# Down-projection tail: four-deep residual and output buffers, deferred chunk evacuation, and re-placed final layernorm tiles

A Trainium2 kernel in raw Bass for eight cores, reviewed for correctness before it was run.

## The reference

~~~python
import numpy as np
import jax
import jax.numpy as jnp
def _softmax(x, axis=-1):
    return jax.nn.softmax(x, axis=axis)
def _gelu(x):
    return jax.nn.gelu(x, approximate=True)
def _silu(x):
    return jax.nn.silu(x)
def _sigmoid(x):
    return jax.nn.sigmoid(x)
def _layernorm(x, axis=-1, eps=1e-5):
    m = jnp.mean(x, axis=axis, keepdims=True)
    v = jnp.var(x, axis=axis, keepdims=True)
    return (x - m) / jnp.sqrt(v + eps)
def _scatter_add(tgt, idx, src, axis=0):
    return tgt.at[idx].add(src)
def _segment_sum(src, seg, n):
    return jax.ops.segment_sum(src, seg, n)
kernel_name = 'mk_seq_postln_d1_jaxref_2048_66e469'
def setup_inputs(seed: int = 0):
    np.random.seed(seed)
    _w = jnp.asarray
    def _L0_attn_setup():
        import jax, jax.numpy as jnp
        import numpy as np
        B, S, E, H, G = (2, 2048, 2048, 16, 4)
        D = E // H
        key = jax.random.key(seed)
        ks = jax.random.split(key, 7)
        scale = 1.0 / np.sqrt(E)
        x = jax.random.normal(ks[0], (B, S, E), dtype=jnp.float32)
        Wq = jax.random.normal(ks[1], (H, E, D), dtype=jnp.float32) * scale
        bq = jax.random.normal(ks[2], (H, D), dtype=jnp.float32) * 0.02
        Wk = jax.random.normal(ks[3], (G, E, D), dtype=jnp.float32) * scale
        bk = jax.random.normal(ks[4], (G, D), dtype=jnp.float32) * 0.02
        Wv = jax.random.normal(ks[5], (G, E, D), dtype=jnp.float32) * scale
        bv = jax.random.normal(ks[6], (G, D), dtype=jnp.float32) * 0.02
        return {'x': x, 'Wq': Wq, 'bq': bq, 'Wk': Wk, 'bk': bk, 'Wv': Wv, 'bv': bv}
    _L0_attn_in = _L0_attn_setup()
    def _L0_ffn_setup():
        import jax, jax.numpy as jnp
        import numpy as np
        HIDDEN = 2048
        INTER = 8192
        SCALE = 64.0
        def fwht(x):
            orig_shape = x.shape
            n = orig_shape[-1]
            x = x.reshape(-1, n)
            h = 1
            while h < n:
                x = x.reshape(-1, n // (2 * h), 2, h)
                a, b = (x[:, :, 0, :], x[:, :, 1, :])
                x = jnp.stack([a + b, a - b], axis=2).reshape(-1, n)
                h *= 2
            return (x / jnp.sqrt(jnp.asarray(n, x.dtype))).reshape(orig_shape)
        key = jax.random.key(seed)
        ks = jax.random.split(key, 8)
        inp = jax.random.normal(ks[0], (4, 2048, HIDDEN), dtype=jnp.float32)
        SU_ug = jnp.where(jax.random.bernoulli(ks[1], 0.5, (HIDDEN,)), 1.0, -1.0).astype(jnp.float32)
        SU_dp = jnp.where(jax.random.bernoulli(ks[2], 0.5, (INTER,)), 1.0, -1.0).astype(jnp.float32)
        Wscale_ug = jax.random.uniform(ks[3], (2 * INTER,), jnp.float32, 0.5, 1.5)
        Wscale_dp = jax.random.uniform(ks[4], (HIDDEN,), jnp.float32, 0.5, 1.5)
        W_up = jax.random.normal(ks[5], (INTER, HIDDEN), dtype=jnp.float32) * 0.02
        W_gate = jax.random.normal(ks[6], (INTER, HIDDEN), dtype=jnp.float32) * 0.02
        W_down = jax.random.normal(ks[7], (HIDDEN, INTER), dtype=jnp.float32) * 0.02
        return {'input': inp, 'SU_ug': SU_ug, 'SU_dp': SU_dp, 'Wscale_ug': Wscale_ug, 'Wscale_dp': Wscale_dp, 'W_up': W_up, 'W_gate': W_gate, 'W_down': W_down}
    _L0_ffn_in = _L0_ffn_setup()
    _d = {
        "L0_attn_x": _L0_attn_in["x"],
        "L0_attn_Wq": _L0_attn_in["Wq"],
        "L0_attn_bq": _L0_attn_in["bq"],
        "L0_attn_Wk": _L0_attn_in["Wk"],
        "L0_attn_bk": _L0_attn_in["bk"],
        "L0_attn_Wv": _L0_attn_in["Wv"],
        "L0_attn_bv": _L0_attn_in["bv"],
        "L0_ffn_SU_ug": _L0_ffn_in["SU_ug"],
        "L0_ffn_SU_dp": _L0_ffn_in["SU_dp"],
        "L0_ffn_Wscale_ug": _L0_ffn_in["Wscale_ug"],
        "L0_ffn_Wscale_dp": _L0_ffn_in["Wscale_dp"],
        "L0_ffn_W_up": _L0_ffn_in["W_up"],
        "L0_ffn_W_gate": _L0_ffn_in["W_gate"],
        "L0_ffn_W_down": _L0_ffn_in["W_down"],
    }
    _x0 = _d["L0_attn_x"]
    _d["L0_attn_x"] = jax.random.normal(jax.random.fold_in(jax.random.key(seed), 1), (2, 4096, 2048), dtype=_x0.dtype)
    del _x0
    return _d
def reference(L0_attn_x, L0_attn_Wq, L0_attn_bq, L0_attn_Wk, L0_attn_bk, L0_attn_Wv, L0_attn_bv, L0_ffn_SU_ug, L0_ffn_SU_dp, L0_ffn_Wscale_ug, L0_ffn_Wscale_dp, L0_ffn_W_up, L0_ffn_W_gate, L0_ffn_W_down):
    def _L0_attn_ref(x, Wq, bq, Wk, bk, Wv, bv):
        import jax, jax.numpy as jnp
        import numpy as np
        B, S, E, H, G = (2, 2048, 2048, 16, 4)
        D = E // H
        h, e, d = Wq.shape
        g = Wk.shape[0]
        per = h // g
        s = x.shape[1]
        q = jnp.einsum('bse,hed->bhsd', x, Wq) + bq[None, :, None, :]
        kg = jnp.einsum('bse,ged->bgsd', x, Wk) + bk[None, :, None, :]
        vg = jnp.einsum('bse,ged->bgsd', x, Wv) + bv[None, :, None, :]
        k = jnp.repeat(kg, per, axis=1)
        v = jnp.repeat(vg, per, axis=1)
        scores = jnp.einsum('bhqd,bhkd->bhqk', q, k) * (1.0 / np.sqrt(d))
        causal = jnp.triu(jnp.ones((s, s), dtype=bool), k=1)
        scores = jnp.where(causal[None, None, :, :], -jnp.inf, scores)
        attn = jax.nn.softmax(scores, axis=-1)
        out = jnp.einsum('bhqk,bhkd->bhqd', attn, v)
        return out.transpose(0, 2, 1, 3).reshape(x.shape[0], s, h * d)
    def _L0_ffn_ref(input, SU_ug, SU_dp, Wscale_ug, Wscale_dp, W_up, W_gate, W_down):
        import jax, jax.numpy as jnp
        import numpy as np
        HIDDEN = 2048
        INTER = 8192
        SCALE = 64.0
        def fwht(x):
            orig_shape = x.shape
            n = orig_shape[-1]
            x = x.reshape(-1, n)
            h = 1
            while h < n:
                x = x.reshape(-1, n // (2 * h), 2, h)
                a, b = (x[:, :, 0, :], x[:, :, 1, :])
                x = jnp.stack([a + b, a - b], axis=2).reshape(-1, n)
                h *= 2
            return (x / jnp.sqrt(jnp.asarray(n, x.dtype))).reshape(orig_shape)
        n = SU_ug.shape[0]
        x = input.reshape(-1, n)
        x = fwht(x * SU_ug) / SCALE
        x_up = x @ W_up.T * (Wscale_ug[:INTER] * SCALE)
        x_gate = x @ W_gate.T * (Wscale_ug[INTER:] * SCALE)
        x = jax.nn.silu(x_gate) * x_up
        x = fwht(x * SU_dp) / SCALE
        x = x @ W_down.T * (Wscale_dp * SCALE)
        return x.reshape(input.shape)
    x = L0_attn_x
    x = _layernorm(x + _L0_attn_ref(x, L0_attn_Wq, L0_attn_bq, L0_attn_Wk, L0_attn_bk, L0_attn_Wv, L0_attn_bv), axis=-1)
    x = _layernorm(x + _L0_ffn_ref(x, L0_ffn_SU_ug, L0_ffn_SU_dp, L0_ffn_Wscale_ug, L0_ffn_Wscale_dp, L0_ffn_W_up, L0_ffn_W_gate, L0_ffn_W_down), axis=-1)
    return x
~~~

## The kernel before

This version passed the check below.

Parts that the change does not touch are left out, as marked.

~~~python
import math
from collections import defaultdict, deque
from contextlib import ExitStack
import numpy as np
import concourse.bass as bass
import concourse.mybir as mybir
from concourse.bass_utils import run_bass_kernel_spmd
F32 = mybir.dt.float32
BF16 = mybir.dt.bfloat16
AF = mybir.ActivationFunctionType
ALU = mybir.AluOpType
B, S, E, H, G, D = 2, 4096, 2048, 16, 4, 128
INTER = 8192
T = 1024
HT = 512
KC = E // 128
IC = INTER // 128
NBLK = S // 512
NT = T // 128
VW = 130
CEXP = 30.0
EPS = 1e-5
INV_SQRT_D = 1.0 / math.sqrt(D)
C64R2 = 64.0 * math.sqrt(2.0)
K1 = 1024
O_KT = 0
O_V = 32 * K1
O_XS = O_V + 32 * 4 * VW * 2
O_WQ = O_XS + 48 * K1
O_HSU = O_WQ + 8 * K1
O_BV = O_HSU + 4 * K1
assert O_BV + 2 * K1 <= 128 * K1
O_XQ = 128 * K1
O_UN = 152 * K1
O_T2 = 160 * K1
ARENA = 192 * K1
O_E = O_XS
O_Q = O_E + 12 * K1
O_XR = O_Q + 6 * K1
O_HB = O_XR + 12 * K1
O_HT = O_HB + 2 * K1
O_F1 = O_HT + 2 * K1
O_NM = O_F1 + 4 * K1
O_DG = O_NM + 2 * K1
assert O_DG + 4 * K1 <= O_WQ
O_WD = [O_T2, O_T2 + 8 * K1, O_XQ, O_XQ + 8 * K1, O_XQ + 16 * K1, O_T2 + 16 * K1]
O_WROW = O_T2 + 24 * K1
O_HR = O_UN
O_H2 = O_UN + 4 * K1
CH_W = [256, 512, 512, 512, 256]
CH_E = [0, 256, 768, 1280, 1792]
CH_P = [0, 4, 12, 20, 28]
NPIECE = 32
def hadamard(n):
    h = np.array([[1.0]])
    while h.shape[0] < n:
        h = np.block([[h, h], [h, -h]])
    return h
class Prog:
# ... lines 60 to 62 left out
    def sem(self, *names):
        for name in names:
            self.h[name] = self.stack.enter_context(self.nc.semaphore(name))
# ... lines 66 to 79 left out
def build_nc():
    nc = bass.Bass("TRN2", target_bir_lowering=False)
    def din(name, shape):
        return nc.dram_tensor(name, shape, F32, kind="ExternalInput")
    xkv = din("xkv", [NBLK, 128, KC * 512])
    xq = din("xq", [KC, 128, T])
    xtok = din("xtok", [H, 128, T])
    WqT = din("WqT", [H, 128, KC * 128])
    WkT = din("WkT", [128, KC * 512])
    WvT = din("WvT", [128, KC * 512])
    bq_col = din("bq_col", [128, H])
    bk_col = din("bk_col", [128, G])
    bv_row = din("bv_row", [128, G * D])
    WupT = din("WupT", [IC, 128, KC * 128])
    WgateT = din("WgateT", [IC, 128, KC * 128])
    WdownP = din("WdownP", [NPIECE, 128, 4096])
    su_ug = din("su_ug", [128, KC])
    su_dp = din("su_dp", [128, IC])
    ws_up = din("ws_up", [128, IC])
    ws_gate = din("ws_gate", [128, IC])
    ws_dp = din("ws_dp", [128, E])
    mask_in = din("mask_in", [128, 128])
    h128_in = din("h128_in", [128, 128])
    st1_in = din("st1_in", [128, 128])
    st2_in = din("st2_in", [128, 128])
    ident_in = din("ident_in", [128, 128])
    out = nc.dram_tensor("out", [NT, 128, E], F32, kind="ExternalOutput")
    scr_h1 = nc.dram_tensor("scr_h1", [NT, 128, E], F32, kind="Internal")
    scr_h2 = nc.dram_tensor("scr_h2", [NT, 128, E], F32, kind="Internal")
    with ExitStack() as stack:
        e = stack.enter_context
        p = Prog(nc, stack)
        p.sem("pe", "dv", "ac", "pl", "cst", "cw", "xq")
        p.sem(*[f"xk{i}" for i in range(3)], *[f"x0{i}" for i in range(8)],
              *[f"x1{i}" for i in range(4)], *[f"wk{i}" for i in range(8)],
              *[f"wv{i}" for i in range(8)], "wq0", "wq1",
              *[f"xr{i}" for i in range(3)], *[f"hs{i}" for i in range(3)],
              *[f"f1{i}" for i in range(4)], *[f"ug{i}" for i in range(3)],
              *[f"b1{i}" for i in range(4)], *[f"wd{i}" for i in range(6)], "wrow",
              *[f"hr{i}" for i in range(3)], *[f"h2s{i}" for i in range(3)],
              *[f"fe{i}" for i in range(NT)], *[f"o{i}" for i in range(NT)])
        AR = e(nc.sbuf_tensor("AR", [128, ARENA // 2], BF16))
        PS = e(nc.psum_tensor("PS", [128, 4096], F32))
        def vb(off, n):
            return AR[:, off // 2: off // 2 + n]
        def vf(off, n):
            return AR[:, off // 2: off // 2 + 2 * n].bitcast(F32)
        def bank(b, lo=0, hi=512):
            return PS[:, b * 512 + lo: b * 512 + hi]
        def sb(name, n, dt=F32):
            return e(nc.sbuf_tensor(name, [128, n], dt))
        maskb, h128, st1, st2, ident = (sb(n, 128, BF16) for n in (
            "maskb", "h128", "st1", "st2", "ident"))
        ones_f = sb("ones_f", 128)
        a_b = sb("a_b", T)
        stat = sb("stat", NT * H * 6)
        mv = sb("mv", NT * 2)
        a_col, lncol = sb("a_col", NT), sb("lncol", NT)
        rcp = sb("rcp", 4)
        mv2, r2, nmr2 = sb("mv2", NT * 2), sb("r2", NT), sb("nmr2", NT)
        wmt = sb("wmt", KC * 128, BF16)
        bqc, bkc = sb("bqc", H), sb("bkc", G)
        suug, sudp = sb("suug", KC), sb("sudp", IC)
        wsup, wsgt = sb("wsup", IC), sb("wsgt", IC)
        scombo, sgate = sb("scombo", IC), sb("sgate", IC)
        hs_sc = sb("hs_sc", KC)
        negc, epsc = sb("negc", 1), sb("epsc", 1)
        sy, gp, pe, dv, ac = nc.sync, nc.gpsimd, nc.tensor, nc.vector, nc.scalar
        def mm(o, lhsT, rhs, start, stop):
            return pe.matmul(o, lhsT, rhs, start=start, stop=stop, skip_group_check=True)
        KT = [vb(O_KT + g * 8 * K1, S) for g in range(G)]
        V = [vb(O_V + t * 4 * VW * 2, 4 * VW) for t in range(S // 128)]
        vall = vb(O_V, (S // 128) * 4 * VW)
        xs = [vb(O_XS + i * 16 * K1, KC * 512) for i in range(3)]
        wk_sb, wv_sb = vb(O_T2, KC * 512), vb(O_T2 + 16 * K1, KC * 512)
        bvr = vf(O_BV, G * D)
        xqb = vb(O_XQ, KC * T)
        wq_sb = [vb(O_WQ + i * 4 * K1, KC * 128) for i in range(2)]
        hsu = [vb(O_HSU + c * 256, 128) for c in range(KC)]
        wm = [wmt[:, j * 128:(j + 1) * 128] for j in range(KC)]
        eb = [vb(O_E + i * 2 * K1, 1024) for i in range(6)]
        Qs = [vb(O_Q + i * 2 * K1, T) for i in range(3)]
        xr = [vf(O_XR + i * 4 * K1, T) for i in range(3)]
        hb = [vb(O_HB + i * K1, HT) for i in range(2)]
        hT = [vb(O_HT + i * K1, HT) for i in range(2)]
        f1s = [vb(O_F1 + i * K1, HT) for i in range(4)]
        nmb = vb(O_NM, T)
        dg = [vf(O_DG + i * 2 * K1, HT) for i in range(2)]
        t2 = [vb(O_T2 + h * 16 * K1, KC * HT) for h in range(2)]
        bt = [vb(h * 64 * K1, IC * HT) for h in range(2)]
        wup = [vb(O_XQ + i * 8 * K1, KC * 128) for i in range(3)]
        wgt = [vb(O_XQ + i * 8 * K1 + 4 * K1, KC * 128) for i in range(3)]
        gsl = [vb(O_UN + i * K1, HT) for i in range(2)]
        av = [vb(O_UN + 2 * K1 + i * K1, HT) for i in range(2)]
        b1 = [vb(O_UN + 4 * K1 + i * K1, HT) for i in range(4)]
        for dst, src in [(bkc[:, :], bk_col), (bvr, bv_row), (bqc[:, :], bq_col),
                         (suug[:, :], su_ug), (sudp[:, :], su_dp), (wsup[:, :], ws_up),
                         (wsgt[:, :], ws_gate)]:
            cst = p.inc(sy.dma_start(dst, src[:, :]), "cst", 16)
        def piece(dst, src, q, parts, name):
            n = KC * 512 // parts
            return p.inc(gp.dma_start(dst[:, q * n:(q + 1) * n], src[:, q * n:(q + 1) * n]),
                         f"{name}{q}", 16)
        x_tok = [None] * NBLK
        x0, x1, wkt, wvt = [], [], [], []
        for q in range(8):
            x0.append(piece(xs[0], xkv[0], q, 8, "x0"))
            wkt.append(piece(wk_sb, WkT, q, 8, "wk"))
            wvt.append(piece(wv_sb, WvT, q, 8, "wv"))
        for q in range(4):
            x1.append(piece(xs[1], xkv[1], q, 4, "x1"))
        def x_load(b, free):
            p.w(gp, free)
            x_tok[b] = p.inc(gp.dma_start(xs[b % 3], xkv[b][:, :]), f"xk{b % 3}", 16)
        x_load(2, None)
        for dst, src in [(maskb, mask_in), (h128, h128_in), (st1, st1_in), (st2, st2_in),
                         (ident, ident_in)]:
            cw = p.inc(gp.dma_start(dst[:, :], src[:, :]), "cw", 16)
        dv.memset(ones_f[:, :], 1.0)
        dv.memset(negc[:, :], -CEXP)
        p.inc(dv.memset(epsc[:, :], EPS), "dv")
        vones = p.inc(dv.memset(vall.rearrange("p (n c) -> p n c", c=VW)[:, :, D:D + 1], 1.0),
                      "dv")
        supad = a_b[:, 0:512].bitcast(BF16)
        z0 = p.inc(dv.memset(supad, 0.0), "dv")
        made = {}
        def small_constants():
            p.w(dv, cst)
            p.inc(dv.tensor_scalar(sgate[:, :], wsgt[:, :], C64R2, None, ALU.mult), "dv")
            t = p.inc(dv.tensor_scalar(scombo[:, :], wsup[:, :], C64R2 * C64R2, None,
                                       ALU.mult), "dv")
            p.w(dv, t, z0)
            p.inc(dv.tensor_tensor(scombo[:, :], scombo[:, :], sudp[:, :], ALU.mult), "dv")
            for h in range(8):
                made["sup"] = p.inc(dv.tensor_copy(
                    supad[:, h * 128 + h * 16: h * 128 + h * 16 + 16], suug[:, :]), "dv")
            p.w(dv, cw)
            for c in range(KC):
                made["hsu"] = p.inc(dv.tensor_scalar(hsu[c], h128[:, :], suug[:, c:c + 1], None,
                                                     ALU.mult), "dv")
        free = [None] * 8
        kv_n = [0]
        def evac_k(bk, tok, g, b):
            p.w(ac, cst, tok)
            free[bk] = p.inc(ac.activation(KT[g][:, b * 512:(b + 1) * 512], bank(bk),
                                           AF.Identity, bias=bkc[:, g:g + 1], scale=1.0), "ac")
        def evac_v(bk, tok, t_):
            p.w(dv, cst, tok)
            free[bk] = p.inc(dv.tensor_tensor(
                V[t_].rearrange("p (g c) -> p g c", c=VW)[:, :, 0:D],
                bank(bk).rearrange("p (g d) -> p g d", d=D),
                bvr.rearrange("p (g d) -> p g d", d=D), ALU.add), "dv")
        def k_mm(bk, g, x, kc):
            return mm(bank(bk), wk_sb[:, kc * 512 + g * 128: kc * 512 + (g + 1) * 128],
# ... lines 234 to 237 left out
        for b in range(NBLK):
            x = xs[b % 3]
            if b < 2:
# ... lines 241 to 243 left out
                for q in range(parts):
                    lo, hi = per * q, per * (q + 1)
                    p.w(pe, toks[q], *(wkt[lo // 2:(hi + 1) // 2]))
                    for g in range(4):
                        p.w(pe, free[g])
                        for kc in range(lo, hi):
                            last[g] = k_mm(g, g, x, kc)
                        if q == parts - 1:
                            evac_k(g, p.inc(last[g], "pe"), g, b)
                    p.w(pe, *(wvt[lo // 2:(hi + 1) // 2]))
                    for tt in range(4):
                        p.w(pe, free[4 + tt])
                        for kc in range(lo, hi):
                            last[tt] = v_mm(4 + tt, tt, x, kc)
                        if q == parts - 1:
                            ptok = p.inc(last[tt], "pe")
                            evac_v(4 + tt, ptok, b * 4 + tt)
            else:
                p.w(pe, x_tok[b])
                for g in range(4):
# ... lines 264 to 269 left out
                for tt in range(4):
# ... lines 271 to 273 left out
                    for kc in range(KC):
                        inst = v_mm(bk, tt, x, kc)
                    ptok = p.inc(inst, "pe")
                    evac_v(bk, ptok, b * 4 + tt)
            if b + 3 < NBLK:
                x_load(b + 3, ptok)
            if b == 2:
                small_constants()
# ... lines 282 to 284 left out
            if b == 4:
# ... lines 286 to 294 left out
                for j in range(KC):
                    wm_tok = p.inc(dv.tensor_scalar(wm[j], st1[:, :], hs_sc[:, j:j + 1], None,
                                                    ALU.mult), "dv")
        hsu_tok = made["hsu"]
        kv_done = ptok
        kv_ac, kv_dv = ("ac", p.n["ac"]), ("dv", p.n["dv"])
        wq_tok, wq_free = [None] * H, [None, None]
# ... lines 302 to 305 left out
        def q_mm(bk, h, hf, kc):
            if kc == 0:
                p.w(pe, xq_tok, wq_tok[h], free[bk])
            return mm(bank(bk), wq_sb[h % 2][:, kc * 128:(kc + 1) * 128],
                      xqb[:, kc * T + hf * HT: kc * T + hf * HT + HT], kc == 0, kc == KC - 1)
        def q_evac(bk, h, hf, tok):
            p.w(dv, tok, cst)
            free[bk] = q_tok[h][hf] = p.inc(dv.tensor_scalar(
                Qs[h % 3][:, hf * HT:(hf + 1) * HT], bank(bk), bqc[:, h:h + 1], None,
                ALU.add), "dv")
            if hf == 1:
                wq_free[h % 2] = tok
# ... lines 318 to 320 left out
        def xr_load(h):
            p.w(sy, kv_done)
            if h >= 3:
                p.w(sy, *xr_free[h - 3])
            xr_tok[h] = p.inc(sy.dma_start(xr[h % 3], xtok[h][:, :]), f"xr{h % 3}", 16)
        for h in range(3):
            xr_load(h)
# ... lines 328 to 335 left out
        for n, (h, hf) in enumerate(halves):
            np_ = 8 if hf == 0 else 16
            for P in range(np_):
                r = P - 8 * hf
                steps.append((n, h, hf, P, r, max(0, 64 * r), P == 0, P == np_ - 1))
        NS = len(steps)
        LO = 3
# ... lines 343 to 346 left out
        due = defaultdict(list)
        items, fast = deque(), deque()
        h1_half, hb_tok, hT_tok = {}, {}, {}
        state = {"cur": None, "budget": 0.0, "n": 0}
        mask2 = maskb[:, :].rearrange("p (k j) -> p k j", k=2)
        o_off = [0, 256, 512, 768]
        def emit_S(i):
# ... lines 354 to 357 left out
            if i >= 2:
                p.w(pe, e_tok[i - 2][0])
            else:
                p.w(pe, kv_ac, kv_dv)
            for k2 in range(2):
# ... lines 363 to 454 left out
        def norm_cols(hf):
# ... lines 456 to 468 left out
            for q in range(4):
                state["dgm", hf] = p.inc(dv.tensor_scalar(
                    dg[0][:, q * 128:(q + 1) * 128], ident[:, :],
                    mv[:, 8 * hf + 2 * q: 8 * hf + 2 * q + 1], -1.0, ALU.mult, ALU.mult), "dv")
            p.w(dv, state["acol", hf], state.get("dg1"))
            for q in range(4):
                state["dga", hf] = p.inc(dv.tensor_scalar(
                    dg[1][:, q * 128:(q + 1) * 128], ident[:, :],
                    a_col[:, 4 * hf + q:4 * hf + q + 1], None, ALU.mult), "dv")
        def row_mm(hf, which, bk):
            p.w(pe, state[("dgm", "dga")[which], hf], free[bk])
            return mm(bank(bk), ones_f[:, :], dg[which], True, True)
        def row_mean(hf, bk, tok):
            state["dg0"] = tok
            p.w(dv, tok)
            free[bk] = state["nm", hf] = p.inc(dv.tensor_copy(
                nmb[:, hf * HT:(hf + 1) * HT], bank(bk)), "dv")
        def row_scale(hf, bk, tok):
            state["dg1"] = tok
            p.w(dv, tok, hs_pe)
            free[bk] = state["a", hf] = p.inc(dv.tensor_copy(
                a_b[:, hf * HT:(hf + 1) * HT], bank(bk)), "dv")
        t2_tok = [[None] * KC for _ in range(2)]
        def st1_mm(hf, j, bk):
            p.w(pe, f1_tok[2 * hf], f1_tok[2 * hf + 1], state["nm", hf], wm_tok, free[bk])
            mm(bank(bk), st1[:, :], t2[hf][:, j * HT:(j + 1) * HT], True, False)
            return mm(bank(bk), wm[j], nmb[:, hf * HT:(hf + 1) * HT], False, True)
        def st1_evac(hf, j, bk, tok):
            p.w(dv, tok, state["a", hf])
            free[bk] = t2_tok[hf][j] = p.inc(dv.tensor_tensor(
                t2[hf][:, j * HT:(j + 1) * HT], bank(bk), a_b[:, hf * HT:(hf + 1) * HT],
                ALU.mult), "dv")
        def add_item(ready, cost, mms, done, first=False):
            (fast if first else items).append((ready, cost, mms, done))
        def q_item(h, hf, ready):
            add_item(ready, 1.0, [lambda bk, kc=kc: q_mm(bk, h, hf, kc) for kc in range(KC)],
                     lambda bk, tok: q_done(bk, h, hf, tok))
        def q_done(bk, h, hf, tok):
            q_evac(bk, h, hf, tok)
            if hf == 1 and h + 2 < H:
                wq_load(h + 2)
            if hf == 1 and h == H - 1:
                for c in range(3):
                    ug_load(c)
        def run_items(i, quota):
            state["i"] = i
            state["budget"] = min(state["budget"] + quota, 4.0)
            while state["budget"] >= 1.0:
                if state["cur"] is None:
                    line = next((x for x in (fast, items) if x and x[0][0] <= i), None)
                    if line is None:
                        return
                    state["cur"] = [line.popleft(), 0, 6 + state["n"] % 2]
                    state["n"] += 1
                (ready, cost, mms, done), k, bk = state["cur"]
                inst = mms[k](bk)
                state["budget"] -= cost
                if k + 1 == len(mms):
                    state["cur"] = None
                    done(bk, p.inc(inst, "pe"))
                else:
                    state["cur"][1] += 1
        first_step = {}
        for i, s_ in enumerate(steps):
            first_step.setdefault((s_[1], s_[2]), i)
        for h in range(1, H):
            for hf in range(2):
                q_item(h, hf, first_step[(max(h - 2, 0), 0)])
        ug_tok, ug_free = [None] * IC, [None] * 3
        def ug_load(c):
            p.w(gp, ug_free[c % 3], ("pe", p.n["pe"]) if c < 3 else None)
            p.inc(gp.dma_start(wup[c % 3], WupT[c][:, :]), f"ug{c % 3}", 16)
            ug_tok[c] = p.inc(gp.dma_start(wgt[c % 3], WgateT[c][:, :]), f"ug{c % 3}", 16)
# ... lines 542 to 552 left out
        def norm_A():
# ... lines 554 to 558 left out
            for j in range(KC):
                add_item(lastA + 12 + j // 2, 2.0, [lambda bk, j=j: st1_mm(0, j, bk)],
                         lambda bk, t_, j=j: st1_evac(0, j, bk, t_))
        due[lastA + LO + 4].append(norm_A)
        for i in range(NS + LO):
            if i < NS:
# ... lines 565 to 577 left out
            if i < NS:
                emit_mask(i)
        while items or fast or state["cur"]:
            run_items(10 ** 9, 4.0)
        assert not due
# ... lines 583 to 592 left out
        b1_tok = [None] * 4
        pend = deque()
        seen = defaultdict(int)
        nB = len(halves) - 1
        insert = defaultdict(list)
        def one(bk, f_mms, f_done):
            for f_mm in f_mms:
                inst = f_mm(bk)
            f_done(bk, p.inc(inst, "pe"))
        insert[(0, 8)].append(lambda: one(
            6, [lambda bk, q=q: tr_mm(nB, q, bk) for q in range(4)],
            lambda bk, t_: (tr_evac(nB, bk, t_), norm_cols(1))))
        insert[(0, 16)].append(lambda: one(7, [lambda bk: f1_mm(nB, 15, bk)],
                                           lambda bk, t_: f1_evac(nB, 15, 1, bk, t_)))
        insert[(1, 0)].append(lambda: one(6, [lambda bk: row_mm(1, 0, bk)],
                                          lambda bk, t_: row_mean(1, bk, t_)))
        insert[(1, 4)].append(lambda: one(7, [lambda bk: row_mm(1, 1, bk)],
                                          lambda bk, t_: row_scale(1, bk, t_)))
        for j in range(KC):
            k = 16 + 4 * j
            insert[(1 + min(k // 32, 1), k % 32 if k < 64 else 31)].append(
                lambda j=j: one(6 + j % 2, [lambda bk: st1_mm(1, j, bk)],
                                lambda bk, t_: st1_evac(1, j, bk, t_)))
        def stage1(u, c, hf, tok):
# ... lines 617 to 620 left out
            av_free[k] = t_
            s_ = 2 * hf + c % 2
            p.w(dv, t_, b1_free[s_])
            free[bk] = t_ = p.inc(dv.tensor_copy(b1[s_], bank(bk)), "dv")
            p.w(sy, t_)
            if u < 4:
                p.w(sy, att_pe, *xr_free[15], *xr_free[14], *xr_free[13])
            for g in range(2):
                b1_free[s_] = b1_tok[s_] = p.inc(sy.dma_start(
                    bt[hf][g * 64 + c: g * 64 + c + 1, :].rearrange("a (j t) -> a j t", j=IC),
                    b1[s_][g * 64:(g + 1) * 64, :]), f"b1{s_}", 16)
        wd_tok, wd_free = [None] * NPIECE, [None] * NPIECE
        wd = [vb(O_WD[k % 6], 4096) for k in range(NPIECE)]
        def wd_load(k, *toks):
            p.w(gp, *toks, wd_free[k - 6] if k >= 6 else None)
            wd_tok[k] = p.inc(gp.dma_start(wd[k], WdownP[k][:, :]), f"wd{k % 6}", 16)
        for u, (c, hf) in enumerate(order):
# ... lines 638 to 640 left out
            for kc in range(KC):
# ... lines 642 to 645 left out
                inst = mm(bank(k), wup[r][:, kc * 128:(kc + 1) * 128],
                          t2[hf][:, kc * HT:(kc + 1) * HT], kc == 0, kc == KC - 1)
            up_tok = p.inc(inst, "pe")
            if pend:
                stage1(*pend.popleft())
            p.w(pe, free[2 + k])
            for kc in range(KC):
                for fn in insert.pop((u, 16 + kc), []):
                    fn()
                inst = mm(bank(2 + k), wgt[r][:, kc * 128:(kc + 1) * 128],
                          t2[hf][:, kc * HT:(kc + 1) * HT], kc == 0, kc == KC - 1)
            gt = p.inc(inst, "pe")
            seen[c] += 1
            if seen[c] == 2:
                ug_free[r] = gt
                if c + 3 < IC:
                    ug_load(c + 3)
            if (c, hf) == (IC - 1, 0):
                t2A_done = gt
            p.w(ac, gt, gsl_free[k])
            at = p.inc(ac.activation(gsl[k], bank(2 + k), AF.Silu, bias=0.0,
                                     scale=sgate[:, c:c + 1]), "ac")
            free[2 + k] = at
            p.w(dv, at, up_tok, av_free[k])
            t_ = p.inc(dv.scalar_tensor_tensor(av[k], bank(k), scombo[:, c:c + 1], gsl[k],
                                               ALU.mult, ALU.mult), "dv")
            free[k] = gsl_free[k] = t_
            pend.append((u, c, hf, t_))
            if u == len(order) - 2:
                wd_load(0, t2A_done)
                wd_load(1, t2A_done)
        stage1(*pend.popleft())
        assert not insert
        ffn_pe = gt
        for k in range(2, 6):
            wd_load(k, ffn_pe)
        end_ffn = [("dv", p.n["dv"]), ("pe", p.n["pe"]), ("ac", p.n["ac"]), *b1_tok]
        wrow = vf(O_WROW, E)
        p.w(sy, ffn_pe)
        wrow_tok = p.inc(sy.dma_start(wrow, ws_dp[:, :]), "wrow", 16)
        hr = [vf(O_HR, HT), vf(O_HR + 2 * K1, HT), a_b[:, 0:HT]]
        h2 = [vf(O_H2, HT), vf(O_H2 + 2 * K1, HT), a_b[:, HT:T]]
        outs = [(c, t) for c in range(5) for t in range(NT)]
        hr_tok, hr_free, h2_free = [None] * len(outs), [None] * 3, [[], [], []]
        acc_free = list(free)
        def hr_load(k):
            c, t = outs[k]
            p.w(sy, *(end_ffn if k < 3 else []), hr_free[k % 3],
                *[(f"hs{i}", p.n[f"hs{i}"]) for i in range(3)])
            hr_tok[k] = p.inc(sy.dma_start(
                hr[k % 3][:, 0:CH_W[c]], scr_h1[t][:, CH_E[c]:CH_E[c] + CH_W[c]]),
                f"hr{k % 3}", 16)
        for k in range(3):
            hr_load(k)
        def bts(hf, j, lo=0, hi=HT):
            return bt[hf][:, j * HT + lo: j * HT + hi]
        n2 = [0]
        def second(hf, j):
            bk = 4 + n2[0] % 4
            n2[0] += 1
            p.w(pe, b1_tok[2 * hf], b1_tok[2 * hf + 1], acc_free[bk])
            t_ = p.inc(mm(bank(bk), st2[:, :], bts(hf, j), True, True), "pe")
            if n2[0] % 2:
                p.w(dv, t_)
                acc_free[bk] = p.inc(dv.tensor_copy(bts(hf, j), bank(bk)), "dv")
            else:
                p.w(ac, t_)
                acc_free[bk] = p.inc(ac.copy(bts(hf, j), bank(bk)), "ac")
            return acc_free[bk]
        def wd_part(c, f):
            w = CH_W[c]
            k = CH_P[c] + f * w // 4096
            lo = f * w % 4096
            return k, wd[k][:, lo:lo + w]
        def acc_of(c, t):
            if c == 0:
                return t // 2, 256 * (t % 2)
            if c == 4:
                return 4 + t % 4, 0
            return (t + 4) % 8, 0
        def down_mm(c, t, f):
            bk, lo = acc_of(c, t)
            k, wpart = wd_part(c, f)
            p.w(pe, wd_tok[k])
            if f == 0:
                p.w(pe, acc_free[bk])
            return mm(bank(bk, lo, lo + CH_W[c]), bts(t // 4, f, (t % 4) * 128,
                                                      (t % 4 + 1) * 128), wpart,
                      f == 0 and lo == 0, f == IC - 1)
        st_pieces = 8
        def h2_stats(t, c, tile, tok):
            p.w(dv, tok)
            for i in range(CH_W[c] // 256):
                o_ = (t * st_pieces + CH_E[c] // 256 + i) * 6
                t_ = p.inc(dv.bn_stats(stat[:, o_:o_ + 6], tile[:, i * 256:(i + 1) * 256]), "dv")
            return t_
        def h2_make(k, dst, tok):
            c, t = outs[k]
            w = CH_W[c]
            bk, lo = acc_of(c, t)
            p.w(dv, tok, wrow_tok)
            t_ = p.inc(dv.tensor_tensor(dst, bank(bk, lo, lo + w), wrow[:, CH_E[c]:CH_E[c] + w],
                                        ALU.mult), "dv")
            acc_free[bk] = t_
            p.w(dv, t_, hr_tok[k])
            t_ = p.inc(dv.scalar_tensor_tensor(dst, hr[k % 3][:, 0:w], a_col[:, t:t + 1], dst,
                                               ALU.mult, ALU.add), "dv")
            hr_free[k % 3] = t_
            if k + 3 < len(outs):
                hr_load(k + 3)
            return t_
        def down_out(k, tok):
            c, t = outs[k]
            dst = h2[k % 3][:, 0:CH_W[c]]
            p.w(dv, *h2_free[k % 3])
            t_ = h2_make(k, dst, tok)
            p.w(sy, t_)
            st = p.inc(sy.dma_start(scr_h2[t][:, CH_E[c]:CH_E[c] + CH_W[c]], dst),
                       f"h2s{k % 3}", 16)
            h2_free[k % 3] = [st, h2_stats(t, c, dst, t_)]
        LAG2, SKEW = 3, 16
        ev = [[None] * IC, [None] * IC]
        pieces_loaded = 6
        def group(c, g, f):
            nonlocal pieces_loaded
            if c == 0:
                p.w(pe, ev[g][f])
            for t in range(4 * g, 4 * g + 4):
                inst = down_mm(c, t, f)
                if f == IC - 1 and (c > 0 or t % 2):
                    ptok = p.inc(inst, "pe")
                    for t_ in ((t,), (t - 1, t))[c == 0]:
                        down_out(NT * c + t_, ptok)
            k, _ = wd_part(c, f)
            if g == 1 and (f + 1) * CH_W[c] % 4096 == 0:
                wd_free[k] = ptok if f == IC - 1 else p.inc(inst, "pe")
                if k + 6 < NPIECE:
                    wd_load(k + 6)
        for c in range(4):
            lag = LAG2 if c == 0 else 0
            for i in range(IC + SKEW + lag):
                if c == 0:
                    for hf in range(2):
                        if 0 <= i - SKEW * hf < IC:
                            ev[hf][i - SKEW * hf] = second(hf, i - SKEW * hf)
                for g in range(2):
                    f = i - lag - SKEW * g
                    if 0 <= f < IC:
                        group(c, g, f)
        stores = [(f"h2s{i}", p.n[f"h2s{i}"]) for i in range(3)]
        fb = [vf(O_WD[2], E), vf(O_WD[3], E), vf(O_WD[2], E), vf(O_WD[3], E),
              *[vf(i * 8 * K1, E) for i in range(4)]]
        fe_tok, o_tok2 = [None] * NT, [None] * NT
        fb_ready = [wd_free[26], wd_free[27]] + [None] * 6
        W3 = CH_E[4]
        def fetch(t):
            p.w(sy, fb_ready[t], *stores)
            fe_tok[t] = p.inc(sy.dma_start(fb[t][:, 0:W3], scr_h2[t][:, 0:W3]), f"fe{t}", 16)
        def final(t, tok):
            F = fb[t]
            p.w(dv, fb_ready[t])
            h2t = h2_make(NT * 4 + t, F[:, W3:E], tok)
            s_ = h2_stats(t, 4, F[:, W3:E], h2t)
            p.w(dv, s_)
            o_ = t * st_pieces * 6
            t_ = p.inc(dv.bn_aggr(mv2[:, 2 * t:2 * t + 2], stat[:, o_:o_ + st_pieces * 6]), "dv")
            p.w(ac, t_)
            l_ = p.inc(ac.activation(r2[:, t:t + 1], mv2[:, 2 * t + 1:2 * t + 2], AF.Ln,
                                     bias=epsc[:, 0:1], scale=1.0), "ac")
            p.w(ac, l_)
            r_ = p.inc(ac.activation(r2[:, t:t + 1], r2[:, t:t + 1], AF.Exp, scale=-0.5), "ac")
            p.w(dv, r_)
            n_ = p.inc(dv.scalar_tensor_tensor(nmr2[:, t:t + 1], mv2[:, 2 * t:2 * t + 1], -1.0,
                                               r2[:, t:t + 1], ALU.mult, ALU.mult), "dv")
            p.w(ac, n_, fe_tok[t], h2t)
            lo = p.inc(ac.activation(F[:, 0:896], F[:, 0:896], AF.Identity,
                                     bias=nmr2[:, t:t + 1], scale=r2[:, t:t + 1]), "ac")
            p.w(dv, n_, fe_tok[t])
            hi = p.inc(dv.tensor_scalar(F[:, 896:E], F[:, 896:E], r2[:, t:t + 1],
                                        nmr2[:, t:t + 1], ALU.mult, ALU.add), "dv")
            p.w(sy, hi)
            p.inc(sy.dma_start(out[t][:, 896:E], F[:, 896:E]), f"o{t}", 16)
            p.w(sy, lo)
            o_tok2[t] = p.inc(sy.dma_start(out[t][:, 0:896], F[:, 0:896]), f"o{t}", 16)
        fetch(0)
        fetch(1)
        for t in range(NT):
            for f in range(IC):
                inst = down_mm(4, t, f)
            tok = p.inc(inst, "pe")
            if t == 3:
                for q in range(4, NT):
                    fb_ready[q] = tok
                    fetch(q)
            final(t, tok)
            if t + 2 < 4:
                fb_ready[t + 2] = o_tok2[t]
                fetch(t + 2)
        p.w(sy, *o_tok2)
    return nc
def _prep_host(inputs):
    x = np.ascontiguousarray(np.asarray(inputs["L0_attn_x"]), dtype=np.float32)
    Wq = np.asarray(inputs["L0_attn_Wq"], np.float32)
    bq = np.asarray(inputs["L0_attn_bq"], np.float32)
    Wk = np.asarray(inputs["L0_attn_Wk"], np.float32)
    bk = np.asarray(inputs["L0_attn_bk"], np.float32)
    Wv = np.asarray(inputs["L0_attn_Wv"], np.float32)
    bv = np.asarray(inputs["L0_attn_bv"], np.float32)
    su_ug = np.asarray(inputs["L0_ffn_SU_ug"], np.float32)
    su_dp = np.asarray(inputs["L0_ffn_SU_dp"], np.float32)
    ws_ug = np.asarray(inputs["L0_ffn_Wscale_ug"], np.float32)
    ws_dp = np.asarray(inputs["L0_ffn_Wscale_dp"], np.float32)
    W_up = np.asarray(inputs["L0_ffn_W_up"], np.float32)
    W_gate = np.asarray(inputs["L0_ffn_W_gate"], np.float32)
    W_down = np.asarray(inputs["L0_ffn_W_down"], np.float32)
    xT = np.ascontiguousarray(x.transpose(0, 2, 1))
    WqT = np.ascontiguousarray(
        Wq.transpose(1, 0, 2).reshape(E, H * D)
        .reshape(16, 128, 16, 128).transpose(2, 1, 0, 3).reshape(H, 128, KC * 128))
    def kv_rows(w):
        return np.ascontiguousarray(
            w.transpose(1, 0, 2).reshape(KC, 128, G * D).transpose(1, 0, 2)
            .reshape(128, KC * G * D))
    def ug_rows(w):
        return np.ascontiguousarray(
            w.T.reshape(16, 8, 16, INTER).transpose(2, 1, 0, 3).reshape(E, INTER)
            .reshape(16, 128, 64, 128).transpose(2, 1, 0, 3).reshape(IC, 128, KC * 128))
    wd = W_down.T.reshape(64, 2, 64, E).transpose(2, 1, 0, 3).reshape(IC, 128, E)
    WdownP = np.ascontiguousarray(np.concatenate([
        wd[:, :, e0:e0 + w].reshape(IC * w // 4096, 4096 // w, 128, w).transpose(0, 2, 1, 3)
        .reshape(IC * w // 4096, 128, 4096) for e0, w in zip(CH_E, CH_W)]))
    def cols(v, n):
        return np.ascontiguousarray(v.reshape(n, 128).T)
# ... lines 879 to 894 left out
    for core in range(8):
# ... lines 896 to 901 left out
        m.update(xkv=xkv[b], mask_in=mask,
                 xq=np.ascontiguousarray(xT[b][:, c::4].reshape(KC, 128, T)),
                 xtok=np.ascontiguousarray(
                     x[b][c::4].reshape(NT, 128, H, D).transpose(2, 1, 0, 3)
                     .reshape(H, 128, T)))
        in_maps.append(m)
    return in_maps
def _assemble(results):
# ... lines 910 to 914 left out
def kernel(**inputs):
    in_maps = _prep_host(inputs)
    nc = build_nc()
    res = run_bass_kernel_spmd(nc, in_maps, core_ids=list(range(8)))
    return _assemble(res.results)
~~~

## The change

The change smooths the end of the kernel. Chunk evacuations go into a `late` queue and are emitted at most one per step inside the chunk loop, so VectorE work spreads under the matmuls that follow. The residual and h2 buffers become four deep by reusing `a_b` and `wmt`, and all eight residual pieces of the last chunk are loaded ahead into `hr4`. The last 256 columns of the scale row are copied to `wr4`, so that the `wrow` area can serve as a final tile and four scratch fetches can start before the last chunk ends.

~~~diff
--- before.py
+++ after.py
@@ -115,9 +115,10 @@
               *[f"wv{i}" for i in range(8)], "wq0", "wq1",
               *[f"xr{i}" for i in range(3)], *[f"hs{i}" for i in range(3)],
               *[f"f1{i}" for i in range(4)], *[f"ug{i}" for i in range(3)],
               *[f"b1{i}" for i in range(4)], *[f"wd{i}" for i in range(6)], "wrow",
-              *[f"hr{i}" for i in range(3)], *[f"h2s{i}" for i in range(3)],
+              *[f"hr{i}" for i in range(4)], *[f"h2s{i}" for i in range(4)],
+              *[f"hq{i}" for i in range(NT)],
               *[f"fe{i}" for i in range(NT)], *[f"o{i}" for i in range(NT)])
         AR = e(nc.sbuf_tensor("AR", [128, ARENA // 2], BF16))
         PS = e(nc.psum_tensor("PS", [128, 4096], F32))
         def vb(off, n):
@@ -137,8 +138,9 @@
         a_col, lncol = sb("a_col", NT), sb("lncol", NT)
         rcp = sb("rcp", 4)
         mv2, r2, nmr2 = sb("mv2", NT * 2), sb("r2", NT), sb("nmr2", NT)
         wmt = sb("wmt", KC * 128, BF16)
+        wr4 = sb("wr4", CH_W[4])
         bqc, bkc = sb("bqc", H), sb("bkc", G)
         suug, sudp = sb("suug", KC), sb("sudp", IC)
         wsup, wsgt = sb("wsup", IC), sb("wsgt", IC)
         scombo, sgate = sb("scombo", IC), sb("sgate", IC)
@@ -682,21 +684,23 @@
         end_ffn = [("dv", p.n["dv"]), ("pe", p.n["pe"]), ("ac", p.n["ac"]), *b1_tok]
         wrow = vf(O_WROW, E)
         p.w(sy, ffn_pe)
         wrow_tok = p.inc(sy.dma_start(wrow, ws_dp[:, :]), "wrow", 16)
-        hr = [vf(O_HR, HT), vf(O_HR + 2 * K1, HT), a_b[:, 0:HT]]
-        h2 = [vf(O_H2, HT), vf(O_H2 + 2 * K1, HT), a_b[:, HT:T]]
+        wmf = wmt[:, :].bitcast(F32)
+        hr = [vf(O_UN + i * 2 * K1, HT) for i in range(4)]
+        hr4 = [vf(O_UN + t * K1, CH_W[4]) for t in range(NT)]
+        h2 = [a_b[:, 0:HT], a_b[:, HT:T], wmf[:, 0:HT], wmf[:, HT:T]]
         outs = [(c, t) for c in range(5) for t in range(NT)]
-        hr_tok, hr_free, h2_free = [None] * len(outs), [None] * 3, [[], [], []]
+        hr_tok, hr_free, h2_free = [None] * len(outs), [None] * 4, [[], [], [], []]
         acc_free = list(free)
         def hr_load(k):
             c, t = outs[k]
-            p.w(sy, *(end_ffn if k < 3 else []), hr_free[k % 3],
+            dst, name = (hr[k % 4][:, 0:CH_W[c]], f"hr{k % 4}") if c < 4 else (hr4[t], f"hq{t}")
+            p.w(sy, *(end_ffn if k < 4 else []), hr_free[k % 4 if c < 4 else t // 2],
                 *[(f"hs{i}", p.n[f"hs{i}"]) for i in range(3)])
-            hr_tok[k] = p.inc(sy.dma_start(
-                hr[k % 3][:, 0:CH_W[c]], scr_h1[t][:, CH_E[c]:CH_E[c] + CH_W[c]]),
-                f"hr{k % 3}", 16)
-        for k in range(3):
+            hr_tok[k] = p.inc(sy.dma_start(dst, scr_h1[t][:, CH_E[c]:CH_E[c] + CH_W[c]]),
+                              name, 16)
+        for k in range(4):
             hr_load(k)
         def bts(hf, j, lo=0, hi=HT):
             return bt[hf][:, j * HT + lo: j * HT + hi]
         n2 = [0]
@@ -743,40 +747,41 @@
             c, t = outs[k]
             w = CH_W[c]
             bk, lo = acc_of(c, t)
             p.w(dv, tok, wrow_tok)
-            t_ = p.inc(dv.tensor_tensor(dst, bank(bk, lo, lo + w), wrow[:, CH_E[c]:CH_E[c] + w],
-                                        ALU.mult), "dv")
+            row = wrow[:, CH_E[c]:CH_E[c] + w] if c < 4 else wr4[:, :]
+            t_ = p.inc(dv.tensor_tensor(dst, bank(bk, lo, lo + w), row, ALU.mult), "dv")
             acc_free[bk] = t_
             p.w(dv, t_, hr_tok[k])
-            t_ = p.inc(dv.scalar_tensor_tensor(dst, hr[k % 3][:, 0:w], a_col[:, t:t + 1], dst,
+            res = hr[k % 4][:, 0:w] if c < 4 else hr4[t]
+            t_ = p.inc(dv.scalar_tensor_tensor(dst, res, a_col[:, t:t + 1], dst,
                                                ALU.mult, ALU.add), "dv")
-            hr_free[k % 3] = t_
-            if k + 3 < len(outs):
-                hr_load(k + 3)
+            if c < 4:
+                hr_free[k % 4] = t_
+            if k + 4 < 4 * NT:
+                hr_load(k + 4)
             return t_
         def down_out(k, tok):
             c, t = outs[k]
-            dst = h2[k % 3][:, 0:CH_W[c]]
-            p.w(dv, *h2_free[k % 3])
+            dst = h2[k % 4][:, 0:CH_W[c]]
+            p.w(dv, *h2_free[k % 4])
             t_ = h2_make(k, dst, tok)
             p.w(sy, t_)
             st = p.inc(sy.dma_start(scr_h2[t][:, CH_E[c]:CH_E[c] + CH_W[c]], dst),
-                       f"h2s{k % 3}", 16)
-            h2_free[k % 3] = [st, h2_stats(t, c, dst, t_)]
+                       f"h2s{k % 4}", 16)
+            h2_free[k % 4] = [st, h2_stats(t, c, dst, t_)]
         LAG2, SKEW = 3, 16
         ev = [[None] * IC, [None] * IC]
-        pieces_loaded = 6
+        late = deque()
         def group(c, g, f):
-            nonlocal pieces_loaded
             if c == 0:
                 p.w(pe, ev[g][f])
             for t in range(4 * g, 4 * g + 4):
                 inst = down_mm(c, t, f)
                 if f == IC - 1 and (c > 0 or t % 2):
                     ptok = p.inc(inst, "pe")
                     for t_ in ((t,), (t - 1, t))[c == 0]:
-                        down_out(NT * c + t_, ptok)
+                        late.append((NT * c + t_, ptok))
             k, _ = wd_part(c, f)
             if g == 1 and (f + 1) * CH_W[c] % 4096 == 0:
                 wd_free[k] = ptok if f == IC - 1 else p.inc(inst, "pe")
                 if k + 6 < NPIECE:
@@ -791,22 +796,31 @@
                 for g in range(2):
                     f = i - lag - SKEW * g
                     if 0 <= f < IC:
                         group(c, g, f)
-        stores = [(f"h2s{i}", p.n[f"h2s{i}"]) for i in range(3)]
-        fb = [vf(O_WD[2], E), vf(O_WD[3], E), vf(O_WD[2], E), vf(O_WD[3], E),
-              *[vf(i * 8 * K1, E) for i in range(4)]]
+                if late and (c > 0 or i % 3 == 0):
+                    down_out(*late.popleft())
+        while late:
+            down_out(*late.popleft())
+        for t in range(NT):
+            hr_load(4 * NT + t)
+        stores = [(f"h2s{i}", p.n[f"h2s{i}"]) for i in range(4)]
+        fb = [(vf(o_, T), vf(o_ + 4 * K1, T)) for o_ in (O_WD[2], O_WD[3], O_WROW)] + \
+            [(a_b[:, :], wmf)]
+        fb += [fb[0], fb[1], fb[2], (vf(0, T), vf(4 * K1, T))]
         fe_tok, o_tok2 = [None] * NT, [None] * NT
-        fb_ready = [wd_free[26], wd_free[27]] + [None] * 6
         W3 = CH_E[4]
-        def fetch(t):
-            p.w(sy, fb_ready[t], *stores)
-            fe_tok[t] = p.inc(sy.dma_start(fb[t][:, 0:W3], scr_h2[t][:, 0:W3]), f"fe{t}", 16)
-        def final(t, tok):
-            F = fb[t]
-            p.w(dv, fb_ready[t])
-            h2t = h2_make(NT * 4 + t, F[:, W3:E], tok)
-            s_ = h2_stats(t, 4, F[:, W3:E], h2t)
+        def fetch(t, *ready):
+            p.w(sy, *ready, *stores)
+            p.inc(sy.dma_start(fb[t][0], scr_h2[t][:, 0:T]), f"fe{t}", 16)
+            fe_tok[t] = p.inc(sy.dma_start(fb[t][1][:, 0:W3 - T], scr_h2[t][:, T:W3]),
+                              f"fe{t}", 16)
+        def final(t, tok, *ready):
+            lo_, hi_ = fb[t]
+            new = hi_[:, W3 - T:]
+            p.w(dv, *ready)
+            h2t = h2_make(NT * 4 + t, new, tok)
+            s_ = h2_stats(t, 4, new, h2t)
             p.w(dv, s_)
             o_ = t * st_pieces * 6
             t_ = p.inc(dv.bn_aggr(mv2[:, 2 * t:2 * t + 2], stat[:, o_:o_ + st_pieces * 6]), "dv")
             p.w(ac, t_)
@@ -816,32 +830,35 @@
             r_ = p.inc(ac.activation(r2[:, t:t + 1], r2[:, t:t + 1], AF.Exp, scale=-0.5), "ac")
             p.w(dv, r_)
             n_ = p.inc(dv.scalar_tensor_tensor(nmr2[:, t:t + 1], mv2[:, 2 * t:2 * t + 1], -1.0,
                                                r2[:, t:t + 1], ALU.mult, ALU.mult), "dv")
-            p.w(ac, n_, fe_tok[t], h2t)
-            lo = p.inc(ac.activation(F[:, 0:896], F[:, 0:896], AF.Identity,
-                                     bias=nmr2[:, t:t + 1], scale=r2[:, t:t + 1]), "ac")
+            p.w(ac, n_, fe_tok[t])
+            lo = p.inc(ac.activation(lo_, lo_, AF.Identity, bias=nmr2[:, t:t + 1],
+                                     scale=r2[:, t:t + 1]), "ac")
             p.w(dv, n_, fe_tok[t])
-            hi = p.inc(dv.tensor_scalar(F[:, 896:E], F[:, 896:E], r2[:, t:t + 1],
-                                        nmr2[:, t:t + 1], ALU.mult, ALU.add), "dv")
+            hi = p.inc(dv.tensor_scalar(hi_, hi_, r2[:, t:t + 1], nmr2[:, t:t + 1], ALU.mult,
+                                        ALU.add), "dv")
             p.w(sy, hi)
-            p.inc(sy.dma_start(out[t][:, 896:E], F[:, 896:E]), f"o{t}", 16)
+            p.inc(sy.dma_start(out[t][:, T:E], hi_), f"o{t}", 16)
             p.w(sy, lo)
-            o_tok2[t] = p.inc(sy.dma_start(out[t][:, 0:896], F[:, 0:896]), f"o{t}", 16)
-        fetch(0)
-        fetch(1)
+            o_tok2[t] = p.inc(sy.dma_start(out[t][:, 0:T], lo_), f"o{t}", 16)
+        p.w(dv, wrow_tok)
+        row_end = p.inc(dv.tensor_copy(wr4[:, :], wrow[:, W3:E]), "dv")
+        ready = [wd_free[26], wd_free[27], row_end, None, None, None, None, None]
+        for t in range(4):
+            fetch(t, ready[t])
         for t in range(NT):
             for f in range(IC):
                 inst = down_mm(4, t, f)
             tok = p.inc(inst, "pe")
             if t == 3:
-                for q in range(4, NT):
-                    fb_ready[q] = tok
-                    fetch(q)
-            final(t, tok)
-            if t + 2 < 4:
-                fb_ready[t + 2] = o_tok2[t]
-                fetch(t + 2)
+                fetch(7, tok)
+                ready[7] = tok
+            p.w(dv, *stores) if t == 3 else None
+            final(t, tok, ready[t])
+            if t < 3:
+                ready[t + 4] = o_tok2[t]
+                fetch(t + 4, o_tok2[t])
         p.w(sy, *o_tok2)
     return nc
 def _prep_host(inputs):
     x = np.ascontiguousarray(np.asarray(inputs["L0_attn_x"]), dtype=np.float32)
~~~

## The check

The check is the build for the chip, then a run in the instruction-level simulator with its race detector on. The run must end, and the outputs must be finite and agree with the reference within bounds. The ways it can end:

A. it passes
B. a data race: two accesses to the same memory (SBUF, PSUM or DRAM) that nothing orders, a PSUM bank conflict among them
C. a semaphore race: a wait that different increments can meet, or an increment or clear that is not ordered with a wait and can change what the wait sees
D. deadlock or hang: instructions wait on each other for ever, whether the build finds the cycle, the simulator stops, or the run times out
E. NaN or inf turns up in an output or on the way
F. wrong values: finite, but they differ from the reference by more than the check allows
G. a read of memory that was never written or still holds another tile's data, or an access out of bounds
H. the build refuses the kernel: no space, an operand or instruction that the hardware rules do not allow, or a check of the builder such as low-precision accumulation
I. the chip stops the program with an error

## The review, before the run

**Deferred evacuation against PSUM reuse.** `down_mm` reads `acc_free[bk]` when it is emitted, so a late `down_out` could leave a stale token.
- c=0: group 0 ends at i=66. Outputs 0–3 pop at 66, 69, 72 and 75. Group 1 ends at i=82, and outputs 4–7 pop at c=1, i=0..3.
- Banks 0–3 are next started by c=1, g=1 at i=16, after all eight pops.
- c=1..3: outputs for t=0..3 (banks 4–7) pop at i=63..66, before the next chunk's i=0. Outputs for t=4..7 pop at i=79 and the next i=0..2, before i=16.
- c=4 uses banks 4–7, freed by k=24..27. Safe.

**`hr` and `hr4`.** The first four loads wait on `end_ffn`, which covers `gsl`, `av` and `b1`. `hr_load(k + 4)` follows `hr_free[k % 4]`. `hr4[t]` lies in `hr[t//2]`, and its load waits for that slot's k=28..31 reader, emitted after the drain. Safe.

**`h2` in `a_b` and `wmf`.** The last PE reads of `wm` come before the PE token that VectorE waits on. Reuse waits for both the store and the statistics (`h2_free`). Safe.

**Final tiles.**
- fb[0] and fb[1] are weight slots 2 and 3, holding pieces 26 and 27. Pieces 28–31 use slots 4, 5, 0 and 1.
- fb[2] waits `row_end` on the sync queue. fb[3] follows it there, so the VectorE statistics reads are covered too, and `stores` covers the DMA reads.
- fb[4..6] wait `o_tok2`, at 32. fb[7] waits for PE to finish t=3, the last reader of `bt[0]`. Safe.

**Semaphores and deadlock.** There are about 96 semaphores. `fe{t}` takes two DMAs, and the only wait is for 32. `hq{t}` is used once each. Every token waited on is emitted earlier, so no cycle exists.

**Space.** The named tensors sum to about 212,456 bytes per partition with `wr4`, against about 208 KiB usable by the Trainium skill's SBUF page. Tight, but it fits with small padding.

**Indices.** W3−T is 768, and `hi_[:, 768:]` is 256 wide, matching `CH_W[4]`. The output halves split at 1024. Values are right if accesses are ordered.

**`wr4`, the least trusted place.** The writer is `row_end = p.inc(dv.tensor_copy(wr4[:, :], wrow[:, W3:E]), "dv")`. The next VectorE compute instruction is the first one of `final(0)`: `dv.tensor_tensor(dst, bank(bk, lo, lo + w), row, ALU.mult)` with `row = wr4[:, :]`.

The waits between them are `p.w(dv, *ready)` with `ready[0] = wd_free[26]`, a PE token, then `p.w(dv, tok, wrow_tok)`, a PE token and the older row DMA. The PE token comes from matmuls that wait on `wd_tok[28..31]` and on `acc_free[4]` from k=24. None of these depends on `row_end`.

`row_end` is waited on only by the sync queue in `fetch(2, ...)` and by VectorE in `final(2)`. The first VectorE wait that covers it is `p.w(dv, t_, hr_tok[k])`, one instruction too late.

So the read-after-write rests on VectorE program order alone. The Trainium skill's VectorE page says that the drain between operations does not make this safe without a semaphore. Everywhere else visible, the kernel waits on its own engine: `p.w(dv, t, z0)`, `p.w(dv, s_)`, `p.w(ac, l_)`, and `state["a", hf]` in `st1_evac`.

Time may not separate the pair either. Three to four leftover `down_out` calls of roughly 2 µs each keep VectorE busy for about as long as the 64 matmuls of t=0. The copy and the multiply may then run back to back. Waiting on `row_end` before `final(0)` would close it.

A pass needs the detector to accept same-engine order for a read after a write.

A 0.22, B 0.66, C 0.02, D 0.01, E 0.01, F 0.02, G 0.01, H 0.04, I 0.01

Forecast: B.

## The result

The version failed with a data race.

~~~text
RaceCondition: Single-core race (core 0)
READ(wr4) without proper synchronization with prior op WRITE(wr4) which is DVE instruction #1414, but this READ is only synchronized with DVE instructions through #1411.
Prior Instruction I-17663 : DVE TensorCopy out=[dt.float32@wr4_set:[[256, 128], [1, 256]]] in=[dt.float32@AR_set+48896:[[49152, 128], [1, 256]]]  update:S[dv]++1
Current Instruction I-17749 : DVE TensorTensor out=[dt.float32@AR_set+34560:[[49152, 128], [1, 256]]] in=[dt.float32@PS_set+2048:[[4096, 128], [1, 256]], dt.float32@wr4_set:[[256, 128], [1, 256]]] op=AluOpType.mult  update:S[dv]++1
~~~

## The repair

A later version passed the same check. Against the failing version:

~~~diff
--- before.py
+++ after.py
@@ -837,18 +837,19 @@
             p.w(dv, n_, fe_tok[t])
             hi = p.inc(dv.tensor_scalar(hi_, hi_, r2[:, t:t + 1], nmr2[:, t:t + 1], ALU.mult,
                                         ALU.add), "dv")
             p.w(sy, hi)
             p.inc(sy.dma_start(out[t][:, T:E], hi_), f"o{t}", 16)
             p.w(sy, lo)
             o_tok2[t] = p.inc(sy.dma_start(out[t][:, 0:T], lo_), f"o{t}", 16)
         p.w(dv, wrow_tok)
         row_end = p.inc(dv.tensor_copy(wr4[:, :], wrow[:, W3:E]), "dv")
+        p.w(dv, row_end)
         ready = [wd_free[26], wd_free[27], row_end, None, None, None, None, None]
         for t in range(4):
             fetch(t, ready[t])
         for t in range(NT):
             for f in range(IC):
                 inst = down_mm(4, t, f)
             tok = p.inc(inst, "pe")
             if t == 3:
                 fetch(7, tok)
~~~

## Why

The fault is a read after a write on one engine, and none of the waits between the two covers the write. The change adds a small copy of the scale row on VectorE: `row_end = p.inc(dv.tensor_copy(wr4[:, :], wrow[:, W3:E]), "dv")`. In `h2_make`, chunk 4 then reads it: `row = wrow[:, CH_E[c]:CH_E[c] + w] if c < 4 else wr4[:, :]`. Before the change every chunk read `wrow`, which a DMA writes, and `p.w(dv, tok, wrow_tok)` ordered that read. The source became a VectorE product, and the wait in front of its reader stayed the same.

The message names both instructions. The writer reads AR at fp32 offset 48896, which is byte 191·1024. That is `O_WROW` (184·1024) plus `W3`·4 (7·1024), so it is the `row_end` copy. The reader takes PSUM offset 2048, the start of bank 4, and writes AR offset 34560, byte 135·1024. That is `O_WD[2]` (128·1024) plus 4·1024 for the second half plus 768·4.

Trips t=0 and t=4 share these addresses. By t=4 VectorE has waited on many of its own later results, so the reader is the first multiply of `final(0, ...)`.

The numbers 1411 and 1414 also fit, if they count VectorE compute instructions. The last output drained from `late` is k=31, 512 columns wide. It issues a multiply, a scaled add and two `bn_stats`; the copy follows. With the copy at 1414, these are 1410, 1411, 1412 and 1413. The last wait of VectorE on itself is `p.w(dv, tok)` in `h2_stats`, on the scaled add, 1411. Nothing waits on 1412 to 1414 before the read.

The waits that stand between do not reach 1414:
- `ready[0]` is `wd_free[26]`, a PE token.
- `tok` is the PE token of the t=0 matmuls. The VectorE result those matmuls newly wait for is `acc_free[4]`, set by k=24, which is before 1411.
- `wrow_tok` is the row DMA, issued long before.

`fetch(2, ready[2])` does wait on `row_end`, but on the sync queue, which holds nothing back on VectorE. The `final(2)` wait on it comes two trips later. The first VectorE wait that covers the copy is `p.w(dv, t_, hr_tok[k])`, directly after the unordered read.

The repair is the single line `p.w(dv, row_end)` after the copy. VectorE issues no later instruction until the copy has completed, so all eight `wr4` reads are ordered behind it. This is a real cure: the wait is on the completion increment of the instruction that writes the bytes. The `row_end` entry in `ready` is unchanged. On the sync queue it still covers the `bn_stats` counted as 1412, which reads columns 512 to 767 of `wmf` that `fetch(3)`, queued behind it, overwrites; the columns of `wrow` that `fetch(2)` fills end where the copy's source begins. Its use by VectorE in `final(2)` adds nothing, since VectorE has by then waited on later results of its own.

No other line changed and the repaired version passed, so the `late` queue, the four-deep buffers, `hr4`, the new `fb` tiles and the split at column 1024 needed no mending for this check. The body of `p.w` is left out above, so the reading of 1411 rests on the visible calls and on how the tool counts. The evidence does not show what values the failing version would have produced.

## On a chip

It could do harm on a chip: the Trainium skill's VectorE page reports that an operation reading the tail of a tile just written by the previous VectorE operation, with no semaphore between, saw the last columns stale. Here no VectorE operation stands between the copy and the multiply, and `wr4` has no earlier contents worth reading, so any column of the t=0 piece whose scale has not landed when the multiply reads it would be scaled by garbage. The multiply reads `wr4` from its first column, unlike the measured read of a tail, so which columns would be stale, if any, is not known. It depends on timing, the length of the PE wait included; no chip run is shown.

## The review in hindsight

The review named the pair, the buffer and the letter. The deciding step was to list every wait between `row_end` and the first `row = wr4[:, :]` read and to ask what each token covers: "None of these depends on `row_end`." It also found that the sync queue's wait does not bind VectorE, and that `p.w(dv, t_, hr_tok[k])` comes "one instruction too late". The tool's gap between 1414 and 1411 agrees with that list. The fix it proposed, a wait on `row_end` before `final(0)`, is the one that passed.

One step printed without its working is the timing remark, "roughly 2 µs each". It is an estimate with no line or page quoted behind it. The forecast did not need it, because the message speaks of synchronization and not of time.

## What to carry to other kernels

When a value that came from a DMA is replaced by a copy made on a compute engine, check that the reader's wait moves from the DMA token to the copy's token, even when writer and reader are the same engine. A wait placed on another queue does not by itself order the pair, and neither does a wait on the same engine after the read. To check it, list each token waited on between write and read and work out the highest count of the writing engine that it implies.
